# A change to a kernel

A Trainium2 kernel in raw Bass. Each change is traced through the code before it is run; then its result is given, and at the end why.

## The inputs

From the reference program:

~~~python
kernel_name = 'mk_dlrm_tower_d1_rec_r8_456d15'
~~~

The reference program's inputs, by name, type and shape:

~~~text
dense_ctx: float32 [2048, 16]
ids: int32 [2048, 39]
tbl_0: float32 [1000, 16]
tbl_1: float32 [1000, 16]
tbl_2: float32 [12500, 16]
tbl_3: float32 [1000, 16]
tbl_4: float32 [12500, 16]
tbl_5: float32 [1250, 16]
tbl_6: float32 [1000, 16]
tbl_7: float32 [12500, 16]
tbl_8: float32 [1000, 16]
tbl_9: float32 [125000, 16]
tbl_10: float32 [125000, 16]
tbl_11: float32 [12500, 16]
tbl_12: float32 [12500, 16]
tbl_13: float32 [125000, 16]
tbl_14: float32 [125000, 16]
tbl_15: float32 [125000, 16]
tbl_16: float32 [1250, 16]
tbl_17: float32 [1000, 16]
tbl_18: float32 [12500, 16]
tbl_19: float32 [12500, 16]
tbl_20: float32 [1000, 16]
tbl_21: float32 [1250, 16]
tbl_22: float32 [125000, 16]
tbl_23: float32 [1250, 16]
tbl_24: float32 [1250, 16]
tbl_25: float32 [12500, 16]
tbl_26: float32 [1000, 16]
tbl_27: float32 [125000, 16]
tbl_28: float32 [125000, 16]
tbl_29: float32 [1000, 16]
tbl_30: float32 [125000, 16]
tbl_31: float32 [125000, 16]
tbl_32: float32 [1250, 16]
tbl_33: float32 [1250, 16]
tbl_34: float32 [1000, 16]
tbl_35: float32 [125000, 16]
tbl_36: float32 [1000, 16]
tbl_37: float32 [125000, 16]
tbl_38: float32 [1000, 16]
W_top1: float32 [208, 512]
b_top1: float32 [512]
W_top2: float32 [512, 256]
b_top2: float32 [256]
W_top3: float32 [256, 1]
L0_rec_W0: float32 [128, 1521]
L0_rec_b0: float32 [128]
L0_rec_W1: float32 [128, 2496]
L0_rec_b1: float32 [128]
~~~

## The kernel

This version passes the check below. Lines that stand in the diff are not repeated here, as marked.

~~~python
# ... lines 1 to 8 stand in the diff
AX_X = mybir.AxisListType.X
P = 128
B, F, D = 2048, 39, 16
H1, OUT = 64, 128
TILES = B // P
HALVES = 2
DH = D // HALVES
COLS = P * DH
BANK = 512
NBANK = COLS // BANK
# ... lines 19 to 42 stand in the diff
        def ps(name, shape):
            return ctx.enter_context(nc.psum_tensor(name, shape, F32))
        def sem(name):
            return ctx.enter_context(nc.semaphore(name))
# ... lines 47 to 87 stand in the diff
        x_staged = sem("x_staged")
        x_written = [sem(f"x_written{h}") for h in range(HALVES)]
        x_loaded = [sem(f"x_loaded{j}") for j in range(NX)]
# ... lines 91 to 102 stand in the diff
        h2_ready = sem("h2_ready")
# ... lines 104 to 111 stand in the diff
            rows = x_dram[i, h]
            return bass.AP(rows.tensor, rows.offset + base * COLS, [[COLS, F], [step * COLS, GROUPS], [1, COLS]])
        def s_view(i, h, k):
            rows = x_dram[i, h]
            return bass.AP(rows.tensor, rows.offset + k * COLS, [[0, UY], [RX * COLS, VX], [1, COLS]])
        def t_view(i, h, j):
            rows = y_dram[i, h]
# ... lines 119 to 127 stand in the diff
            def write_x(i):
# ... lines 129 to 143 stand in the diff
                sp.dma_start(y_dram[i, h], l0_out[0:H1, h, :]).then_inc(y_written[h], 16)
            def load_t(i, h):
                sp.wait_ge(y_written[h], 16 * (i + 1))
                for j in range(RY):
                    sp.dma_start(t_tiles[:, h, j, :], t_view(i, h, j)).then_inc(t_loaded[h][j], 16)
# ... lines 149 to 189 stand in the diff
                pool.wait_ge(x_transposed, i * HALVES)
                gather(i)
        @block.tensor
        def _(pe):
            emb_v = emb[:].rearrange("p (f d) -> p f d", d=D)
            def transpose_x(i):
                pe.wait_ge(gathered, (i + 1) * (16 * F))
                pe.sem_inc(transpose_begun, 1)
                for h in range(HALVES):
                    for d in range(DH):
# ... lines 200 to 243 stand in the diff
                    for kt, feat in enumerate((feat_a, feat_b)):
                        last = nc.tensor.matmul(head_banks[m], wt1_sb[:, kt, m * P:(m + 1) * P], feat[:, cols],
                                                start=(kt == 0), stop=(kt == 1))
                    last.then_inc(h1_summed, 1)
            def head2(q):
                pe.wait_ge(h1_ready, M1 * (q + 1))
                for m in range(M2):
                    if q > 0:
                        pe.wait_ge(h2_ready, M2 * (q - 1) + m + 1)
                    for kt in range(M1):
                        last = nc.tensor.matmul(head_banks[M1 + m], wt2_sb[:, kt, m * P:(m + 1) * P],
                                                h1_sb[:, q % 2, kt, :], start=(kt == 0), stop=(kt == M1 - 1))
# ... lines 256 to 273 stand in the diff
                if 1 <= q <= QB:
                    head2(q - 1)
                if q >= 2:
                    head3(q - 2)
        @block.scalar
        def _(act):
# ... lines 280 to 314 stand in the diff
                for m in range(M1):
                    act.wait_ge(h1_summed, M1 * q + m + 1)
                    nc.scalar.activation(h1_sb[:, q % 2, m, :], head_banks[m], ACT.Relu,
                                         bias=bt1_sb[:, m:m + 1]).then_inc(h1_ready, 1)
            def take2(q):
                if q >= 2:
                    act.wait_ge(y_summed, q - 1)
                for m in range(M2):
                    act.wait_ge(h2_summed, M2 * q + m + 1)
                    nc.scalar.activation(h2_sb[:, q % 2, m, :], head_banks[M1 + m], ACT.Relu,
                                         bias=bt2_sb[:, m:m + 1]).then_inc(h2_ready, 1)
            for q in range(QB + 1):
                if q < QB:
                    take1(q)
                if q >= 1:
# ... lines 330 to 358 stand in the diff
                nc.vector.tensor_reduce(feat_b[H1:P, bass.ds(i * P, P)], rows, AX_X, ALU.add).then_inc(reduced0, 1)
            def reduce1(i):
# ... lines 361 to 384 stand in the diff
                nc.vector.tensor_copy(y_sb[:, q * BANK:(q + 1) * BANK],
                                      head_banks[M1 + M2][0:1, :]).then_inc(y_ready, 1)
def shifts(j, r):
# ... lines 388 to 397 stand in the diff
                    continue
                seen.add((min(h, m), max(h, m)))
                forward[r * GROUPS + g, n] = h * F + m
                if h != m:
                    backward[r * GROUPS + g, n] = m * F + h
# ... lines 403 to 413 stand in the diff
def rows_or_zero(w, place):
    laid = np.zeros(place.shape + (w.shape[0],), w.dtype)
    laid[place >= 0] = w.T[place[place >= 0]]
    return laid
def kernel(**inputs):
    import concourse.bacc as bacc
# ... lines 420 to 436 stand in the diff
        "wt2": a["W_top2"].reshape(M1, P, HID2).transpose(1, 0, 2),
        "bt2": a["b_top2"].reshape(M2, P).T,
        "wt3": a["W_top3"].reshape(M2, P).T,
        "ident": np.eye(P, dtype=np.float32),
    }
    arrays |= {f"tbl_{f}": a[f"tbl_{f}"] for f in range(F)}
    arrays = {f"in_{name}": np.ascontiguousarray(x) for name, x in arrays.items()}
    nc = bacc.Bacc("TRN2", target_bir_lowering=False, num_devices=1)
# ... lines 445 to 451 stand in the diff
    return result.results[0]["out_y"]
~~~

## The check

Each version is built for the chip and then run in the instruction-level simulator with its race detector on. The run must end, and the outputs must be finite and agree with the reference within bounds. A version can fail by a data race, a semaphore race, a deadlock, NaN or inf, wrong values, a read of memory that it has not written, or a refusal by the build. The simulator fills memory that was never written with NaN and refuses most reads of bytes that still belong to an earlier tile.

## Change 1, to the kernel above

~~~diff
--- before.py
+++ after.py
@@ -1,8 +1,10 @@
+from collections import namedtuple
 from contextlib import ExitStack
 import concourse.bass as bass
 import numpy as np
 from concourse import mybir
 F32 = mybir.dt.float32
+F32R = mybir.dt.float32r
 I32 = mybir.dt.int32
 ALU = mybir.AluOpType
 ACT = mybir.ActivationFunctionType
@@ -19,24 +21,40 @@
 GROUPS = 3
 P0 = GROUPS * F
 SHIFT_BASE_STEP = [(0, 0), (35, 5), (4, 22), (0, 5), (28, 0)]
-PAIRS = [(0, 1), (0, 3), (0, 2), (1, 2), (1, 4), (3, 4), (2, 4)]
 NX = len(SHIFT_BASE_STEP)
-N0 = len(PAIRS)
 XROWS = max(b + s * (GROUPS - 1) for b, s in SHIFT_BASE_STEP) + F
 COPIES = [(at, min(F, XROWS - at)) for at in range(0, XROWS, F)]
 RY, RX, UY, VX = 4, 5, 16, 8
-N1 = RY * RX
-NZ = 6
-REDUCE_AT = 10
+STEPS0 = [(None, [(0, 2), (1, 2)]), (None, [(1, 4), (2, 4)]), ([(3, 4)], [(0, 1), (0, 3)])]
+STEPS1 = [([(k, 0), (k, 1)], [(k, 2), (k, 3)]) for k in range(RX)]
+REDUCE_AT = 2
+NPLAIN = NSPLIT = 2
 HID1, HID2 = 512, 256
 M1, M2 = HID1 // P, HID2 // P
 QB = B // BANK
-BASE = N0
-PER_TILE = 2 * (N0 + N1)
-AT_L0_ODD, AT_L1_EVEN, AT_L0_EVEN, AT_L1_ODD = 0, N0, N0 + N1, 2 * N0 + N1
-AT_L1_LAST = N0 + N1
-assert PER_TILE % NZ == 0
-def interaction_kernel(nc, *, dense_t, ids, tables, w0a, w0b, b0, w1, b1, wt1, bt1, wt2, bt2, wt3, ident, out):
+TILES_PER_Q = TILES // QB
+Count = namedtuple("Count", "units plains splits")
+def size(steps):
+    splits = sum(split is not None for split, _ in steps)
+    return Count(len(steps) + splits, len(steps), splits)
+def plus(*counts):
+    return Count(*(sum(column) for column in zip(*counts)))
+C0, C1 = size(STEPS0), size(STEPS1)
+PROLOGUE = Count(0, 0, 0)
+L0_ODD = C0
+L1_EVEN = plus(C0, C0)
+L0_EVEN = L1_LAST = plus(C0, C0, C1)
+L1_ODD = plus(C0, C0, C1, C0)
+PER_TILE = plus(C0, C0, C1, C1)
+assert PER_TILE.plains % NPLAIN == 0 and PER_TILE.splits % NSPLIT == 0
+def before(i, turn):
+    return Count(*(i * per + at for per, at in zip(PER_TILE, turn)))
+def products_of(steps, split):
+    return [pair for step in steps for pair in (step[0] if split else step[1]) or ()]
+PLAIN0, SPLIT0 = products_of(STEPS0, False), products_of(STEPS0, True)
+PLAIN1, SPLIT1 = products_of(STEPS1, False), products_of(STEPS1, True)
+def interaction_kernel(nc, *, dense_t, ids, tables, w0_plain, w0_split, b0, w1_plain, w1_split, b1,
+                       wt1, bt1, wt2, bt2, wt3, ident, out):
     with ExitStack() as ctx:
         def sb(name, shape, dt=F32):
             return ctx.enter_context(nc.sbuf_tensor(name, shape, dt))
@@ -47,41 +65,55 @@
         x_dram = nc.dram_tensor("x_rows", [TILES, HALVES, XROWS, COLS], F32, kind="Internal").ap()
         y_dram = nc.dram_tensor("y_rows", [TILES, HALVES, H1, COLS], F32, kind="Internal").ap()
         ident_sb = sb("ident_sb", [P, P])
-        ids_all = sb("ids_all", [P, TILES * F], I32)
         ids_now = sb("ids_now", [P, F], I32)
         emb = sb("emb", [P, F * D])
-        x_stage = sb("x_stage", [F, HALVES, COLS])
+        x_stage = sb("x_stage", [P, COLS])
         x_tiles = sb("x_tiles", [P0, NX, COLS])
         s_tiles = sb("s_tiles", [P, HALVES, RX, COLS])
         t_tiles = sb("t_tiles", [P, HALVES, RY, COLS])
-        z_ring = sb("z_ring", [P, NZ, COLS])
+        plain_ring = sb("plain_ring", [P, NPLAIN, 2, COLS])
+        split_whole = sb("split_whole", [P, 2, COLS])
+        high_ring = sb("high_ring", [P, NSPLIT, 2, COLS], F32R)
+        low_ring = sb("low_ring", [P, NSPLIT, 2, COLS], F32R)
         l0_out = sb("l0_out", [P, HALVES, COLS])
         l1_out = sb("l1_out", [P, HALVES, COLS])
-        w0_sb = sb("w0_sb", [P0, N0 * OUT])
-        w0b_sb = sb("w0b_sb", [P0, N0 * OUT])
-        w1_sb = sb("w1_sb", [P, N1, OUT])
+        w0_sb = sb("w0_sb", [P0, len(PLAIN0), OUT])
+        w0_high = sb("w0_high", [P0, len(SPLIT0), OUT], F32R)
+        w0_low = sb("w0_low", [P0, len(SPLIT0), OUT], F32R)
+        w1_sb = sb("w1_sb", [P, len(PLAIN1), OUT])
+        w1_high = sb("w1_high", [P, len(SPLIT1), OUT], F32R)
+        w1_low = sb("w1_low", [P, len(SPLIT1), OUT], F32R)
         b0_sb = sb("b0_sb", [P, 1])
         b1_sb = sb("b1_sb", [P, 1])
         feat_a = sb("feat_a", [P, B])
         feat_b = sb("feat_b", [P, B])
-        wt1_sb = sb("wt1_sb", [P, 2, HID1])
-        wt2_sb = sb("wt2_sb", [P, M1, HID2])
         wt3_sb = sb("wt3_sb", [P, M2])
         bt1_sb = sb("bt1_sb", [P, M1])
         bt2_sb = sb("bt2_sb", [P, M2])
-        h1_sb = z_ring[:, 0:4, :].rearrange("p (b m) (q c) -> p b (m q) c", b=2, c=BANK)
-        h2_sb = z_ring[:, 4:6, :].rearrange("p b (m c) -> p b m c", c=BANK)
-        y_sb = sb("y_sb", [1, B])
+        w0_plain_in = plain_ring[0:P0, 0, :, :].rearrange("p a c -> p (a c)")[:, 0:2 * len(PLAIN0) * OUT]
+        w0_plain_in = w0_plain_in.rearrange("p (o n c) -> p o n c", o=2, c=OUT)
+        w0_split_in = plain_ring[0:P0, 1, :, :].rearrange("p a c -> p (a c)")[:, 0:2 * len(SPLIT0) * OUT]
+        w0_split_in = w0_split_in.rearrange("p (o n c) -> p o n c", o=2, c=OUT)
+        w1_split_in = l1_out[:].rearrange("p a c -> p (a c)")[:, 0:len(SPLIT1) * OUT]
+        w1_split_in = w1_split_in.rearrange("p (n c) -> p n c", c=OUT)
+        wt1_sb = s_tiles[:, 0, 0, :].rearrange("p (a c) -> p a c", c=HID1)
+        wt2_sb = s_tiles[:, 0, 1, :].rearrange("p (a c) -> p a c", c=HID2)
+        h1_sb = plain_ring[:].rearrange("p b m (q c) -> p b (m q) c", c=BANK)
+        h2_sb = split_whole[:].rearrange("p b (m c) -> p b m c", c=BANK)
+        y_sb = l1_out[0:1, :, :].rearrange("p a c -> p (a c)")
         ps_x = ps("ps_x", [P, HALVES, COLS])
         ps_0 = ps("ps_0", [P, COLS])
         ps_1 = ps("ps_1", [P, COLS])
+        head_banks = [acc[:, q * BANK:(q + 1) * BANK]
+                      for acc in (ps_x[:, 0, :], ps_x[:, 1, :], ps_0, ps_1) for q in range(2)]
         consts_in = sem("consts_in")
         ids_in = sem("ids_in")
-        ids_copied = sem("ids_copied")
         gathered = sem("gathered")
         gather_begun = sem("gather_begun")
         transpose_begun = sem("transpose_begun")
-        w0_summed = sem("w0_summed")
+        weights_summed = sem("weights_summed")
+        weights_high = sem("weights_high")
+        weights_split = sem("weights_split")
         feat_zeroed = sem("feat_zeroed")
         dense_in = sem("dense_in")
         x_transposed = sem("x_transposed")
@@ -91,12 +123,16 @@
         s_loaded = [[sem(f"s_loaded{h}_{k}") for k in range(RX)] for h in range(HALVES)]
         t_loaded = [[sem(f"t_loaded{h}_{j}") for j in range(RY)] for h in range(HALVES)]
         y_written = [sem(f"y_written{h}") for h in range(HALVES)]
-        products_formed = sem("products_formed")
-        products_used = sem("products_used")
+        units_formed = sem("units_formed")
+        highs_formed = sem("highs_formed")
+        lows_formed = sem("lows_formed")
+        plains_used = sem("plains_used")
+        splits_used = sem("splits_used")
         l0_evacuated = sem("l0_evacuated")
         l1_evacuated = sem("l1_evacuated")
         reduced0 = sem("reduced0")
         reduced1 = sem("reduced1")
+        head_weights_in = sem("head_weights_in")
         h1_summed = sem("h1_summed")
         h1_ready = sem("h1_ready")
         h2_summed = sem("h2_summed")
@@ -104,8 +140,10 @@
         y_summed = sem("y_summed")
         y_ready = sem("y_ready")
         y_out = sem("y_out")
-        CONSTS = 11
-        head_banks = [acc[:, q * BANK:(q + 1) * BANK] for acc in (ps_0, ps_1, ps_x[:, 0, :], ps_x[:, 1, :]) for q in range(2)]
+        consts = ((ident_sb, ident), (w0_plain_in, w0_plain), (w0_split_in, w0_split), (b0_sb, b0),
+                  (w1_split_in, w1_split), (w1_sb, w1_plain), (b1_sb, b1), (wt3_sb, wt3), (bt1_sb, bt1),
+                  (bt2_sb, bt2))
+        CONSTS_LANDED = 16 * len(consts)
         block = ctx.enter_context(nc.Block())
         def x_view(i, h, j):
             base, step = SHIFT_BASE_STEP[j]
@@ -119,9 +157,7 @@
             return bass.AP(rows.tensor, rows.offset + j * COLS, [[RY * COLS, UY], [0, VX], [1, COLS]])
         @block.sync
         def _(sp):
-            sp.dma_start(ids_all[:], ids).then_inc(ids_in, 16)
-            for dst, src in ((ident_sb, ident), (w0_sb, w0a), (w0b_sb, w0b), (b0_sb, b0), (w1_sb, w1), (b1_sb, b1),
-                             (wt1_sb, wt1), (wt2_sb, wt2), (wt3_sb, wt3), (bt1_sb, bt1), (bt2_sb, bt2)):
+            for dst, src in consts:
                 sp.dma_start(dst[:], src).then_inc(consts_in, 16)
             sp.wait_ge(feat_zeroed, 1)
             sp.dma_start(feat_b[0:D, :], dense_t).then_inc(dense_in, 16)
@@ -129,15 +165,16 @@
                 for h in range(HALVES):
                     sp.wait_ge(x_staged, 2 * i + h + 1)
                     for at, count in COPIES:
-                        sp.dma_start(x_dram[i, h, at:at + count], x_stage[0:count, h, :]).then_inc(x_written[h], 16)
+                        sp.dma_start(x_dram[i, h, at:at + count], x_stage[h * 64:h * 64 + count, :])\
+                            .then_inc(x_written[h], 16)
             def load_x(i, h):
                 sp.wait_ge(x_written[h], 16 * len(COPIES) * (i + 1))
-                for j in range(NX):
+                for j in (2, 0, 1, 4, 3):
                     sp.dma_start(x_tiles[:, j, :], x_view(i, h, j)).then_inc(x_loaded[j], 16)
-            def load_s(i, h, free_from=None):
+            def load_s(i, h, turn=None):
                 for k in range(RX):
-                    if free_from is not None:
-                        sp.wait_ge(products_formed, free_from + RY * (k + 1))
+                    if turn is not None:
+                        sp.wait_ge(units_formed, turn.units + 2 * (k + 1))
                     sp.dma_start(s_tiles[:, h, k, :], s_view(i, h, k)).then_inc(s_loaded[h][k], 16)
             def write_y(i, h):
                 sp.wait_ge(l0_evacuated, 2 * i + h + 1)
@@ -149,41 +186,42 @@
             write_x(0)
             load_x(0, 0)
             load_s(0, 0)
-            sp.wait_ge(products_formed, BASE)
+            sp.wait_ge(units_formed, C0.units)
             load_x(0, 1)
-            load_s(0, 1)
             write_y(0, 0)
             load_t(0, 0)
+            load_s(0, 1)
             write_y(0, 1)
             load_t(0, 1)
             with sp.Fori(0, TILES - 1) as i:
-                base = i * PER_TILE + BASE
                 write_x(i + 1)
-                sp.wait_ge(products_formed, base + AT_L1_EVEN)
+                sp.wait_ge(units_formed, before(i, L1_EVEN).units)
                 load_x(i + 1, 0)
-                load_s(i + 1, 0, base + AT_L1_EVEN)
+                load_s(i + 1, 0, before(i, L1_EVEN))
                 write_y(i + 1, 0)
                 load_t(i + 1, 0)
-                sp.wait_ge(products_formed, base + AT_L1_ODD)
+                sp.wait_ge(units_formed, before(i, L1_ODD).units)
                 load_x(i + 1, 1)
-                load_s(i + 1, 1, base + AT_L1_ODD)
+                load_s(i + 1, 1, before(i, L1_ODD))
                 write_y(i + 1, 1)
                 load_t(i + 1, 1)
+            sp.wait_ge(units_formed, before(TILES - 1, L1_LAST).units)
+            sp.dma_start(wt1_sb, wt1).then_inc(head_weights_in, 16)
+            sp.dma_start(wt2_sb, wt2).then_inc(head_weights_in, 16)
             sp.wait_ge(y_ready, QB)
-            sp.dma_start(out.rearrange("b o -> o b"), y_sb[:]).then_inc(y_out, 16)
+            sp.dma_start(out.rearrange("b o -> o b"), y_sb).then_inc(y_out, 16)
             sp.wait_ge(y_out, 16)
         @block.gpsimd
         def _(pool):
             def gather(i):
-                nc.gpsimd.tensor_copy(ids_now[:], ids_all[:, bass.ds(i * F, F)]).then_inc(ids_copied, 1)
-                pool.wait_ge(ids_copied, i + 1)
+                pool.dma_start(ids_now[:], ids[i]).then_inc(ids_in, 16)
+                pool.wait_ge(ids_in, (i + 1) * 16)
                 pool.sem_inc(gather_begun, 1)
                 for f in range(F):
                     nc.gpsimd.indirect_dma_start(
                         out=emb[:, f * D:(f + 1) * D], out_offset=None, in_=tables[f],
                         in_offset=bass.IndirectOffsetOnAxis(ap=ids_now[:, f:f + 1], axis=0),
                     ).then_inc(gathered, 16)
-            pool.wait_ge(ids_in, 16)
             gather(0)
             with pool.Fori(1, TILES) as i:
                 pool.wait_ge(gathered, i * (16 * F))
@@ -200,44 +238,69 @@
                         last = nc.tensor.transpose(ps_x[0:F, h, d * P:(d + 1) * P], emb_v[:, :, h * DH + d],
                                                    ident_sb[:])
                     last.then_inc(x_transposed, 1)
-            def products(acc, weights, rows, start, count, slot):
-                for n in range(count):
-                    pe.wait_ge(products_formed, start + (n + 1))
+            def plain(acc, weights, unit, slot, rows, first, last):
+                for n in range(len(unit)):
                     for q in range(COLS // BANK):
                         cols = slice(q * BANK, (q + 1) * BANK)
-                        last = nc.tensor.matmul(acc[:, cols], weights(n), z_ring[0:rows, (slot + n) % NZ, cols],
-                                                start=(n == 0), stop=(n == count - 1))
-                    last.then_inc(products_used, 1)
-            def layer0(start, slot):
-                products(ps_0, lambda n: w0_sb[:, n * OUT:(n + 1) * OUT], P0, start, N0, slot)
-            def layer1(start, slot):
-                products(ps_1, lambda n: w1_sb[:, n, :], P, start, N1, slot)
-            pe.wait_ge(consts_in, 16 * CONSTS)
+                        mm = nc.tensor.matmul(acc[:, cols], weights[:, n, :], plain_ring[0:rows, slot, n, cols],
+                                              start=(first and n == 0), stop=(last and n == len(unit) - 1))
+                mm.then_inc(plains_used, 1)
+            def split(acc, high, low, unit, slot, rows, last):
+                for n in range(len(unit)):
+                    passes = ((high, high_ring), (low, high_ring), (high, low_ring))
+                    for m, (weights, ring) in enumerate(passes):
+                        for q in range(COLS // BANK):
+                            cols = slice(q * BANK, (q + 1) * BANK)
+                            mm = nc.tensor.matmul(acc[:, cols], weights[:, n, :], ring[0:rows, slot, n, cols],
+                                                  start=False, stop=(last and n == len(unit) - 1 and m == 2))
+                mm.then_inc(splits_used, 1)
+            def layer(acc, steps, rows, whole, high, low, done, turn):
+                at = at_split = plains = splits = units = 0
+                for step, (split_unit, plain_unit) in enumerate(steps):
+                    end = step == len(steps) - 1
+                    units += 1 if split_unit is None else 2
+                    pe.wait_ge(units_formed, done.units + units)
+                    plain(acc, whole[:, at:at + len(plain_unit), :], plain_unit, (turn.plains + plains) % NPLAIN,
+                          rows, step == 0, end and split_unit is None)
+                    at += len(plain_unit)
+                    plains += 1
+                    if split_unit is not None:
+                        pe.wait_ge(lows_formed, done.splits + (splits + 1))
+                        cut = slice(at_split, at_split + len(split_unit))
+                        split(acc, high[:, cut, :], low[:, cut, :], split_unit, (turn.splits + splits) % NSPLIT,
+                              rows, end)
+                        at_split += len(split_unit)
+                        splits += 1
+            def layer0(i, turn):
+                layer(ps_0, STEPS0, P0, w0_sb, w0_high, w0_low, before(i, turn), turn)
+            def layer1(i, turn):
+                layer(ps_1, STEPS1, P, w1_sb, w1_high, w1_low, before(i, turn), turn)
+            pe.wait_ge(consts_in, CONSTS_LANDED)
             transpose_x(0)
-            pe.wait_ge(w0_summed, 1)
-            layer0(0, 0)
+            pe.wait_ge(weights_split, 2)
+            layer0(0, PROLOGUE)
             with pe.Fori(0, TILES - 1) as i:
-                base = i * PER_TILE + BASE
+                pe.wait_ge(l0_evacuated, i * HALVES + 1)
+                layer0(i, L0_ODD)
                 pe.wait_ge(x_staged, (i + 1) * HALVES)
                 transpose_x(i + 1)
-                pe.wait_ge(l0_evacuated, i * HALVES + 1)
-                layer0(base + AT_L0_ODD, BASE + AT_L0_ODD)
                 pe.wait_ge(l1_evacuated, i * HALVES + 1)
-                layer1(base + AT_L1_EVEN, BASE + AT_L1_EVEN)
+                layer1(i, L1_EVEN)
                 pe.wait_ge(l0_evacuated, i * HALVES + 2)
-                layer0(base + AT_L0_EVEN, BASE + AT_L0_EVEN)
+                layer0(i, L0_EVEN)
                 pe.wait_ge(l1_evacuated, i * HALVES + 2)
-                layer1(base + AT_L1_ODD, BASE + AT_L1_ODD)
+                layer1(i, L1_ODD)
             i = TILES - 1
-            base = i * PER_TILE + BASE
             pe.wait_ge(l0_evacuated, i * HALVES + 1)
-            layer0(base + AT_L0_ODD, BASE + AT_L0_ODD)
+            layer0(i, L0_ODD)
             pe.wait_ge(l1_evacuated, i * HALVES + 1)
-            layer1(base + AT_L1_EVEN, BASE + AT_L1_EVEN)
+            layer1(i, L1_EVEN)
             pe.wait_ge(l1_evacuated, i * HALVES + 2)
-            layer1(base + AT_L1_LAST, BASE + AT_L1_LAST)
+            layer1(i, L1_LAST)
             def head1(q):
                 cols = slice(q * BANK, (q + 1) * BANK)
+                pe.wait_ge(reduced0, TILES_PER_Q * (q + 1))
+                pe.wait_ge(reduced1, TILES_PER_Q * (q + 1) + 1)
                 for m in range(M1):
                     if q > 0:
                         pe.wait_ge(h1_ready, M1 * (q - 1) + m + 1)
@@ -256,18 +319,18 @@
                     last.then_inc(h2_summed, 1)
             def head3(q):
                 pe.wait_ge(h2_ready, M2 * (q + 1))
-                if q > 0:
+                if q == 0:
+                    pe.wait_ge(l1_evacuated, TILES * HALVES + 1)
+                else:
                     pe.wait_ge(y_ready, q)
                 for kt in range(M2):
                     last = nc.tensor.matmul(head_banks[M1 + M2][0:1, :], wt3_sb[:, kt:kt + 1],
                                             h2_sb[:, q % 2, kt, :], start=(kt == 0), stop=(kt == M2 - 1))
                 last.then_inc(y_summed, 1)
             pe.wait_ge(dense_in, 16)
-            pe.wait_ge(reduced0, TILES)
-            pe.wait_ge(reduced1, TILES)
+            pe.wait_ge(head_weights_in, 32)
+            pe.wait_ge(x_staged, TILES * HALVES)
             pe.wait_ge(l0_evacuated, TILES * HALVES)
-            pe.wait_ge(l1_evacuated, TILES * HALVES + 1)
-            pe.wait_ge(x_staged, TILES * HALVES)
             for q in range(QB + 2):
                 if q < QB:
                     head1(q)
@@ -280,35 +343,77 @@
             def stage_x(i):
                 for h in range(HALVES):
                     act.wait_ge(x_transposed, i * HALVES + h + 1)
-                    nc.scalar.activation(x_stage[:, h, :], ps_x[0:F, h, :], ACT.Copy).then_inc(x_staged, 1)
-            def evacuate0(h, used):
-                act.wait_ge(products_used, used)
+                    nc.scalar.activation(x_stage[h * 64:h * 64 + F, :], ps_x[0:F, h, :], ACT.Copy)\
+                        .then_inc(x_staged, 1)
+            def high(steps, rows, done, turn, which):
+                unit = [split for split, _ in steps if split is not None][which]
+                formed = 0
+                for split, _ in [step for step in steps]:
+                    formed += 1
+                    if split is not None:
+                        if which == 0:
+                            break
+                        which -= 1
+                        formed += 1
+                order = [split for split, _ in steps if split is not None].index(unit)
+                act.wait_ge(units_formed, done.units + formed)
+                if not isinstance(done.splits, int) or done.splits + order >= NSPLIT:
+                    act.wait_ge(splits_used, done.splits + (order + 1 - NSPLIT))
+                n = len(unit)
+                nc.scalar.activation(high_ring[0:rows, (turn.splits + order) % NSPLIT, 0:n, :],
+                                     split_whole[0:rows, 0:n, :], ACT.Copy).then_inc(highs_formed, 1)
+            def highs0(i, turn):
+                for which in range(C0.splits):
+                    high(STEPS0, P0, before(i, turn), turn, which)
+            def high1(i, turn, which):
+                high(STEPS1, P, before(i, turn), turn, which)
+            def evacuate0(i, h, turn):
+                done = before(i, turn)
+                act.wait_ge(splits_used, done.splits + C0.splits)
                 nc.scalar.activation(l0_out[:, h, :], ps_0[:], ACT.Relu, bias=b0_sb[:]).then_inc(l0_evacuated, 1)
-            def evacuate1(h, used):
-                act.wait_ge(products_used, used)
+            def evacuate1(i, h, turn):
+                done = before(i, turn)
+                act.wait_ge(splits_used, done.splits + C1.splits)
                 nc.scalar.activation(l1_out[:, h, :], ps_1[:], ACT.Relu, bias=b1_sb[:]).then_inc(l1_evacuated, 1)
             act.sem_inc(l1_evacuated, 1)
-            act.wait_ge(consts_in, 16 * CONSTS)
+            act.wait_ge(consts_in, CONSTS_LANDED)
+            nc.scalar.activation(w1_high[:], w1_split_in, ACT.Copy).then_inc(weights_high, 1)
+            act.wait_ge(weights_summed, 2)
+            nc.scalar.activation(w0_high[:], w0_split_in[:, 0, :, :], ACT.Copy).then_inc(weights_high, 1)
             stage_x(0)
-            evacuate0(0, BASE)
+            highs0(0, PROLOGUE)
+            evacuate0(0, 0, PROLOGUE)
             with act.Fori(0, TILES - 1) as i:
-                base = i * PER_TILE + BASE
+                highs0(i, L0_ODD)
+                high1(i, L1_EVEN, 0)
+                evacuate0(i, 1, L0_ODD)
                 for h in range(HALVES):
                     act.wait_ge(x_written[h], (i + 1) * (16 * len(COPIES)))
                 stage_x(i + 1)
-                evacuate0(1, base + AT_L0_ODD + N0)
-                evacuate1(0, base + AT_L1_EVEN + N1)
+                for which in range(1, C1.splits):
+                    high1(i, L1_EVEN, which)
+                act.wait_ge(reduced1, i + 1)
+                evacuate1(i, 0, L1_EVEN)
+                highs0(i, L0_EVEN)
+                high1(i, L1_ODD, 0)
                 act.wait_ge(y_written[0], (i + 1) * 16)
                 act.wait_ge(reduced0, i + 1)
-                evacuate0(0, base + AT_L0_EVEN + N0)
-                evacuate1(1, base + AT_L1_ODD + N1)
+                evacuate0(i, 0, L0_EVEN)
+                for which in range(1, C1.splits):
+                    high1(i, L1_ODD, which)
+                evacuate1(i, 1, L1_ODD)
                 act.wait_ge(y_written[1], (i + 1) * 16)
-                act.wait_ge(reduced1, i + 1)
             i = TILES - 1
-            base = i * PER_TILE + BASE
-            evacuate0(1, base + AT_L0_ODD + N0)
-            evacuate1(0, base + AT_L1_EVEN + N1)
-            evacuate1(1, base + AT_L1_LAST + N1)
+            highs0(i, L0_ODD)
+            high1(i, L1_EVEN, 0)
+            evacuate0(i, 1, L0_ODD)
+            for which in range(1, C1.splits):
+                high1(i, L1_EVEN, which)
+            act.wait_ge(reduced1, i + 1)
+            evacuate1(i, 0, L1_EVEN)
+            for which in range(C1.splits):
+                high1(i, L1_LAST, which)
+            evacuate1(i, 1, L1_LAST)
             def take1(q):
                 if q >= 2:
                     act.wait_ge(h2_summed, M2 * (q - 1))
@@ -330,29 +435,54 @@
                     take2(q - 1)
         @block.vector
         def _(dve):
-            def layer0(start, slot, i, h):
-                ready = set()
-                for n, (a, b) in enumerate(PAIRS):
-                    for j in (a, b):
-                        if j not in ready:
-                            dve.wait_ge(x_loaded[j], (i * HALVES + h + 1) * 16)
-                            ready.add(j)
-                    form(z_ring[0:P0, (slot + n) % NZ, :], x_tiles[:, a, :], x_tiles[:, b, :], start, n)
-            def form(z, a, b, start, n):
-                if not isinstance(start, int) or start + n >= NZ:
-                    dve.wait_ge(products_used, start + (n + 1 - NZ))
-                nc.vector.tensor_tensor(z, a, b, ALU.mult).then_inc(products_formed, 1)
-            def layer1(start, slot, i, h, reductions=()):
-                for n in range(N1):
-                    k, j = divmod(n, RY)
-                    if j == 0:
-                        dve.wait_ge(s_loaded[h][k], (i + 1) * 16)
-                    if k == 0:
-                        dve.wait_ge(t_loaded[h][j], (i + 1) * 16)
-                    form(z_ring[:, (slot + n) % NZ, :], s_tiles[:, h, k, :], t_tiles[:, h, j, :], start, n)
-                    if n == REDUCE_AT:
-                        for reduce in reductions:
-                            reduce()
+            def form(out, unit, left, right, done):
+                def operand(tiles, indices):
+                    if len(set(indices)) == 1:
+                        one = tiles[:, indices[0], :].unsqueeze(1)
+                        return one if len(indices) == 1 else one.broadcast_to([one.shape[0], 2, COLS])
+                    return tiles[:, indices[0]:indices[1] + 1:indices[1] - indices[0], :]
+                nc.vector.tensor_tensor(out[:, 0:len(unit), :], operand(left, [a for a, _ in unit]),
+                                        operand(right, [b for _, b in unit]), ALU.mult).then_inc(units_formed, 1)
+            def layer(steps, rows, left, right, done, turn, arrived, between=None):
+                plains = splits = 0
+                for step, (split_unit, plain_unit) in enumerate(steps):
+                    if split_unit is not None:
+                        arrived(split_unit)
+                        if not isinstance(done.splits, int) or done.splits + splits >= 1:
+                            dve.wait_ge(lows_formed, done.splits + splits)
+                        form(split_whole[0:rows], split_unit, left, right, done)
+                    arrived(plain_unit)
+                    if not isinstance(done.plains, int) or done.plains + plains >= NPLAIN:
+                        dve.wait_ge(plains_used, done.plains + (plains + 1 - NPLAIN))
+                    form(plain_ring[0:rows, (turn.plains + plains) % NPLAIN], plain_unit, left, right, done)
+                    plains += 1
+                    if split_unit is not None:
+                        n = len(split_unit)
+                        slot = (turn.splits + splits) % NSPLIT
+                        splits += 1
+                        dve.wait_ge(highs_formed, done.splits + splits)
+                        nc.vector.tensor_tensor(low_ring[0:rows, slot, 0:n, :], split_whole[0:rows, 0:n, :],
+                                                high_ring[0:rows, slot, 0:n, :].bitcast(F32),
+                                                ALU.subtract).then_inc(lows_formed, 1)
+                    if step == REDUCE_AT and between is not None:
+                        between()
+            def layer0(i, turn, tile, h):
+                waited = set()
+                def arrived(unit):
+                    for j in sorted({j for pair in unit for j in pair} - waited):
+                        dve.wait_ge(x_loaded[j], (tile * HALVES + h + 1) * 16)
+                        waited.add(j)
+                layer(STEPS0, P0, x_tiles, x_tiles, before(i, turn), turn, arrived)
+            def layer1(i, turn, h, between=None):
+                waited = set()
+                def arrived(unit):
+                    for k, j in unit:
+                        if ("s", k) not in waited:
+                            dve.wait_ge(s_loaded[h][k], (i + 1) * 16)
+                        if ("t", j) not in waited:
+                            dve.wait_ge(t_loaded[h][j], (i + 1) * 16)
+                        waited.update((("s", k), ("t", j)))
+                layer(STEPS1, P, s_tiles[:, h], t_tiles[:, h], before(i, turn), turn, arrived, between)
             def reduce0(i):
                 dve.wait_ge(l0_evacuated, (i + 1) * HALVES)
                 rows = l0_out[H1:P, :, :].rearrange("p h (d b) -> p b (h d)", b=P)
@@ -361,24 +491,35 @@
                 dve.wait_ge(l1_evacuated, (i + 1) * HALVES + 1)
                 rows = l1_out[:].rearrange("p h (d b) -> p b (h d)", b=P)
                 nc.vector.tensor_reduce(feat_a[:, bass.ds(i * P, P)], rows, AX_X, ALU.add).then_inc(reduced1, 1)
-            def batch_tile(i, reductions):
-                base = i * PER_TILE + BASE
-                layer0(base + AT_L0_ODD, BASE + AT_L0_ODD, i, 1)
-                layer1(base + AT_L1_EVEN, BASE + AT_L1_EVEN, i, 0, reductions)
-                layer0(base + AT_L0_EVEN, BASE + AT_L0_EVEN, i + 1, 0)
-                layer1(base + AT_L1_ODD, BASE + AT_L1_ODD, i, 1)
+            def reduce_both(i):
+                reduce1(i - 1)
+                reduce0(i)
+            def batch_tile(i, between):
+                layer0(i, L0_ODD, i, 1)
+                layer1(i, L1_EVEN, 0, between)
+                layer0(i, L0_EVEN, i + 1, 0)
+                layer1(i, L1_ODD, 1)
             nc.vector.memset(feat_b[0:H1, :], 0.0).then_inc(feat_zeroed, 1)
-            dve.wait_ge(consts_in, 16 * CONSTS)
-            nc.vector.tensor_tensor(w0_sb[:], w0_sb[:], w0b_sb[:], ALU.add).then_inc(w0_summed, 1)
-            layer0(0, 0, 0, 0)
-            batch_tile(0, [lambda: reduce0(0)])
+            dve.wait_ge(consts_in, CONSTS_LANDED)
+            nc.vector.tensor_tensor(w0_sb[:], w0_plain_in[:, 0], w0_plain_in[:, 1], ALU.add).then_inc(weights_summed, 1)
+            nc.vector.tensor_tensor(w0_split_in[:, 0], w0_split_in[:, 0], w0_split_in[:, 1],
+                                    ALU.add).then_inc(weights_summed, 1)
+            dve.wait_ge(weights_high, 1)
+            nc.vector.tensor_tensor(w1_low[:], w1_split_in, w1_high[:].bitcast(F32), ALU.subtract)\
+                .then_inc(weights_split, 1)
+            dve.wait_ge(weights_high, 2)
+            nc.vector.tensor_tensor(w0_low[:], w0_split_in[:, 0], w0_high[:].bitcast(F32), ALU.subtract)\
+                .then_inc(weights_split, 1)
+            dve.wait_ge(weights_split, 2)
+            dve.sem_inc(reduced1, 1)
+            layer0(0, PROLOGUE, 0, 0)
+            batch_tile(0, lambda: reduce0(0))
             with dve.Fori(1, TILES - 1) as i:
-                batch_tile(i, [lambda: reduce1(i - 1), lambda: reduce0(i)])
+                batch_tile(i, lambda: reduce_both(i))
             i = TILES - 1
-            base = i * PER_TILE + BASE
-            layer0(base + AT_L0_ODD, BASE + AT_L0_ODD, i, 1)
-            layer1(base + AT_L1_EVEN, BASE + AT_L1_EVEN, i, 0, [lambda: reduce1(i - 1), lambda: reduce0(i)])
-            layer1(base + AT_L1_LAST, BASE + AT_L1_LAST, i, 1)
+            layer0(i, L0_ODD, i, 1)
+            layer1(i, L1_EVEN, 0, lambda: reduce_both(i))
+            layer1(i, L1_LAST, 1)
             reduce1(i)
             for q in range(QB):
                 dve.wait_ge(y_summed, q + 1)
@@ -388,10 +529,11 @@
     base, step = SHIFT_BASE_STEP[j]
     return [(r + base + step * g) % F for g in range(GROUPS)]
 def layer0_rows():
-    forward = np.full((P0, N0), -1)
-    backward = np.full((P0, N0), -1)
+    pairs = PLAIN0 + SPLIT0
+    forward = np.full((P0, len(pairs)), -1)
+    backward = np.full((P0, len(pairs)), -1)
     seen = set()
-    for n, (a, b) in enumerate(PAIRS):
+    for n, (a, b) in enumerate(pairs):
         for r in range(F):
             for g, (h, m) in enumerate(zip(shifts(a, r), shifts(b, r))):
                 if (min(h, m), max(h, m)) in seen:
@@ -403,11 +545,11 @@
     assert len(seen) == F * (F + 1) // 2
     return forward, backward
 def layer1_rows():
-    place = np.full((P, N1), -1)
+    pairs = PLAIN1 + SPLIT1
+    place = np.full((P, len(pairs)), -1)
     for p in range(P):
         u, v = divmod(p, VX)
-        for n in range(N1):
-            k, j = divmod(n, RY)
+        for n, (k, j) in enumerate(pairs):
             if RX * v + k < F:
                 place[p, n] = (RY * u + j) * F + RX * v + k
     return place
@@ -420,17 +562,20 @@
     from concourse.bass_utils import run_bass_kernel_spmd
     a = {name: np.asarray(x) for name, x in inputs.items()}
     forward, backward = layer0_rows()
+    w0 = np.stack([rows_or_zero(a["L0_rec_W0"], place) for place in (forward, backward)], axis=1)
+    w1 = rows_or_zero(a["L0_rec_W1"], layer1_rows())
     w_top1 = np.zeros((P, 2, HID1), a["W_top1"].dtype)
     w_top1[:, 0] = a["W_top1"][H1:H1 + OUT]
     w_top1[0:D, 1] = a["W_top1"][H1 + OUT:]
     w_top1[H1:, 1] = a["W_top1"][0:H1]
     arrays = {
         "dense_t": a["dense_ctx"].T,
-        "ids": a["ids"].reshape(TILES, P, F).transpose(1, 0, 2).reshape(P, TILES * F),
-        "w0a": rows_or_zero(a["L0_rec_W0"], forward).reshape(P0, N0 * OUT),
-        "w0b": rows_or_zero(a["L0_rec_W0"], backward).reshape(P0, N0 * OUT),
+        "ids": a["ids"].reshape(TILES, P, F),
+        "w0_plain": w0[:, :, :len(PLAIN0)],
+        "w0_split": w0[:, :, len(PLAIN0):],
         "b0": a["L0_rec_b0"].reshape(P, 1),
-        "w1": rows_or_zero(a["L0_rec_W1"], layer1_rows()),
+        "w1_plain": w1[:, :len(PLAIN1)],
+        "w1_split": w1[:, len(PLAIN1):],
         "b1": a["L0_rec_b1"].reshape(P, 1),
         "wt1": w_top1,
         "bt1": a["b_top1"].reshape(M1, P).T,
@@ -445,7 +590,7 @@
     aps = {name: nc.dram_tensor(name, x.shape, mybir.dt.from_np(x.dtype), kind="ExternalInput").ap()
            for name, x in arrays.items()}
     out = nc.dram_tensor("out_y", (B, 1), F32, kind="ExternalOutput").ap()
-    names = ("dense_t", "ids", "w0a", "w0b", "b0", "w1", "b1", "wt1", "bt1", "wt2", "bt2", "wt3", "ident")
+    names = ("dense_t", "ids", "w0_plain", "w0_split", "b0", "w1_plain", "w1_split", "b1", "wt1", "bt1", "wt2", "bt2", "wt3", "ident")
     interaction_kernel(nc, tables=[aps[f"in_tbl_{f}"] for f in range(F)], out=out,
                        **{name: aps[f"in_{name}"] for name in names})
     result = run_bass_kernel_spmd(nc, [arrays], core_ids=[0])
~~~

### Trace

1. Hunks in order.
 - Header: adds `F32R`, replaces `PAIRS` with `STEPS0`/`STEPS1`, and adds `Count` arithmetic.
 - Allocations: `ids_all`, `z_ring`, `w0b_sb`, `y_sb`, `wt1_sb`, `wt2_sb` go. `plain_ring`, `split_whole`, `high_ring`, `low_ring` and high/low weights come; several names become views. `head_banks` is reordered.
 - Semaphores: `units_formed`, `highs_formed`, `lows_formed`, `plains_used`, `splits_used`, three weight semaphores, `head_weights_in`.
 - Sync: constants, `x_stage` at partitions 0/64, `load_x` order, late head weights, `y_sb` out.
 - Pool: a DMA of `ids[i]`.
 - PE: `plain`, `split`, `layer`, and head waits.
 - ACT: `high`, evacuations, and `reduced1` moved.
 - DVE: paired products, low parts, reductions.
 - Host: weight layouts.

2. Does SBUF fit? Bytes per partition: 512+156+2496+4096+20480+40960+32768 = 101468. Rings 16384+8192+16384+16384 give 158812. l0/l1 outputs give 175196. w0 parts 3072+512+512 give 179292; w1 parts 3×5120 give 194652; biases and features 8+16384 give 211044; small head tensors give 211076. The limit is about 208 KiB, some 212,800, so about 1,700 bytes remain. PSUM is still 8 KiB + 4 + 4, all eight banks.

3. Counts. `STEPS0` gives C0=(4,3,1) and `STEPS1` gives C1=(10,5,5). Turns: L0_ODD (4,3,1), L1_EVEN (8,6,2), L0_EVEN=L1_LAST (18,11,7), L1_ODD (22,14,8). PER_TILE=(28,16,12), even in plains and splits. The end of L1_ODD is (32,19,13), which is the next tile's L0_ODD. Slots therefore stay static and agree.

4. Layer 0 pairs: the six plain pairs plus (3,4) are the same seven as before, so coverage by the seen-set is unchanged. Host `w0` is [117,2,7,128], cut at 6, matching `[P0,2,6,128]` and `[P0,2,1,128]`. Layer 1 cuts 20 into 10+10 in `PLAIN1+SPLIT1` order. The view sizes 1536, 256 and 1280 floats fit in 2048.

5. Setup order. DVE sums the w0 weights (`weights_summed` 2). ACT forms `w1_high`, waits 2, then forms `w0_high`. DVE waits `weights_high` 1 and 2 and subtracts. PE waits `weights_split` 2, which covers `w0_sb` through DVE→ACT→DVE. Could the first product overwrite `w0_plain_in` or `w0_split_in` in `plain_ring` too soon? `dve.wait_ge(weights_split, 2)` precedes `layer0`, and ACT's read is covered by `weights_high` 2.

6. Operands. (0,1),(0,3) gives a broadcast tile 0 and slice 1:4:2, tiles 1 and 3. (1,4),(2,4) gives 1:3:1 and broadcast 4. Layer 1 gives broadcast `s` and `t` 0:2 or 2:4. ACT writes `x_stage` from PSUM 0:39 to partitions 64:103, and copy sources use the same base. The F32R matmuls have F32R on both sides, produced by ACT and DVE. high·high + low·high + high·low loses only low·low, which is tiny.

7. Split slots. In `high` for `STEPS0`, formed=3: plain, plain, split. DVE does form it third. For `STEPS1`, order k gives 2k+1, also right. ACT waits `splits_used >= done+order-1`, which frees the slot two back; at i=0 L0_ODD this is ≥0, and split index 1 has an unused slot. DVE rewrites `split_whole` only after `lows_formed` reaches all earlier splits, which implies the highs. PE waits `lows_formed`, implying the high part as well.

8. Plain slots. Prologue step 2 is index 2, and waits `plains_used >= 1`. L0_ODD at tile 0 has plains 3 and waits ≥2. PE step waits at 1, 2, 4 units match. Both layers end in a split with stop, so the evacuation waits on `splits_used` (prologue 1, L0_ODD 12i+2, EVEN 12i+7, L0_EVEN 12i+8, ODD 12i+13) cover the last matmul.

9. Is there a cycle? Sync prologue: x(0,0), s, wait 4 units, x(0,1), y(0,0), t. ACT at i: highs0, the first EVEN high, `evacuate0(i,1)`. That EVEN unit needs s/t of half 0, loaded before sync waits for the odd evacuation, so it proceeds. PE transposes i+1 after L0_ODD, before ACT's `stage_x`. DVE at EVEN step 2 waits for `l0_evacuated` 2i+2, already queued ahead on ACT, then ACT's `reduced1` wait is met. Middle tile 7: before `evacuate1(7,0)`, ACT needs `reduced1` 8 = initial 1 + reductions 0..6; `reduce1(6)` is the seventh. Last tile: L1_LAST starts at 438 units, and its highs follow EVEN's evacuation. No cycle appears.

10. Tile reuse. `load_s` waits two units per k; `load_t` follows the last one. x half 0 reload waits 28i+8, half 1 waits 28i+22. `l0_out` keeps its `y_written` and `reduced0` waits. `l1_out` half 0 is protected by `reduced1`, half 1 follows it on ACT. Pool replaces `ids_now` only after the earlier gathers' full count and waits 16(i+1) before reading it.

11. Head. The weights enter `s_tiles[:,0,0:2]` after 28·15+18=438 units, when EVEN has read them all. Banks: h1 uses `ps_x` (wait `x_staged` 32), h2 uses `ps_0` (`l0_evacuated` 32), y uses `ps_1` (`l1_evacuated` 33=1+32). `head1(3)` waits 16 and 17. `h1_sb` and `h2_sb` reuse rings whose readers ACT has seen finish through the last `splits_used` wait.

12. Does `y_sb`, now `l1_out[0:1]`, clobber what `reduce1(15)` reads? `head3(0)` follows `head1(2)`, which proves only `reduced1` 13, so y_summed 1 does not prove the last reduction finished. Both accesses are on DVE, though, the read first and the write later. The Trainium skill's page on VectorE says the next op does not start until the pipe empties, and its warning concerns reading fresh writes. The TensorE page calls the queue strict FIFO. This is a write after an earlier read, so the order holds; a detector stricter than the queue remains a small risk. ACT's writes of `l1_out` are covered by `reduce1`'s own wait for 33.

13. Forecast: counts, slots and aliases close. The riskiest new access is the `tensor_copy` into `y_sb` over `l1_out`, closed by `reduce1(i)` standing ahead of it in the same DVE queue. A pass is expected, with a race report on that access as the main alternative.

Verdict before the run: it passes the check (chance of passing: 77 in 100).

### Result

The version failed with a data race.

~~~text
RaceCondition: Single-core race (core 0)
WRITE(l1_out) without proper synchronization with prior op READ(l1_out) which is DVE instruction #677, but this WRITE is only synchronized with DVE instructions through #676.
Prior Instruction I-1955 : DVE TensorReduce wait:S[l1_evacuated]>=33 out=[dt.float32@feat_a_set+1920:[[2048, 128], [1, 128]]] in=[dt.float32@l1_out_set:[[2048, 128], [1, 128], [128, 16]]] op=AluOpType.add axis=AxisListType.X  update:S[reduced1]++1
Current Instruction I-1957 : DVE TensorCopy wait:S[y_summed]>=1 out=[dt.float32@l1_out_set:[[2048, 1], [1, 512]]] in=[dt.float32@ps_1_set:[[1024, 1], [1, 512]]]  update:S[y_ready]++1
~~~

## Trying a fix

The message sets I-1957, the first `tensor_copy` into `y_sb`, against I-1955, the `reduce1(15)` read of `l1_out`: DVE instruction #677, where the write is ordered only through #676. Change 1 made `y_sb` a view of `l1_out[0:1]`. Step 12 saw the pair but took queue order for completion. The copy's wait, `y_summed` >= 1, comes from `head3(0)`, behind `head1(2)`, which asks `reduced1` >= 13: the initial 1 plus `reduce1(0)` to `reduce1(11)`. Nothing counts the sixteenth reduction. A repair can let DVE see `reduced1` reach 1 + 16 = 17 before its first copy. A wait straight after `reduce1(i)` does so and keeps the alias; one wait serves all four copies. The other printed DVE rewrites of a DVE-read buffer have waits.

~~~diff
--- before.py
+++ after.py
@@ -522,4 +522,5 @@
             layer1(i, L1_LAST, 1)
             reduce1(i)
+            dve.wait_ge(reduced1, TILES + 1)
             for q in range(QB):
                 dve.wait_ge(y_summed, q + 1)
~~~

Only completed reductions and the initial increment bring `reduced1` to 17, so every copy is ordered after the last read of `l1_out`. The wait cannot deadlock: `reduce1(15)` needs only `l1_evacuated` 33, which ACT reaches before the head. No memory is added. The remaining risk is a fault hidden behind the first copy, in the later head steps, the output DMA, or the values from the split F32R products; those paths trace clean, so a pass is likely. Chance of passing: 88 in 100.

The patched version passed the check.

The run confirms that a count of 17 ahead of the copies removes the reported race; the patched version was not run on a chip. The patch cures the fault with a real edge, keeps the alias and moves no other work. "Nothing counts the sixteenth reduction" goes too far: `head1(3)` waits for 17, ahead of `head3(1)`, so only the first copy lacked that cover.

## Why change 1 failed

The rule comes from the message: the checker does not take DVE program order as ordering a write after an earlier DVE read; a wait or an explicit drain must cover the read. Before the change `y_sb` was its own tensor, and PE waited for `reduced1` to reach `TILES` ahead of all head work.

Harm on a chip is not settled. The Trainium skill's TensorE page calls the DVE queue strict FIFO, yet its VectorE page says the DRAIN is no visibility fence and an op that is not held starts earlier. The stale cases measured there are reads after writes, not this write after a read.

The trace in hindsight. Step 12 went wrong. It found the exact pair and the value 13, then closed it with "This is a write after an earlier read, so the order holds". It took program order on DVE as enough, and a detector stricter than the queue as only a small risk. It also took from the VectorE page that the next op waits for an empty pipe, leaving out the page's sentence that an op which is not held starts earlier.

Printed code pointed the other way. In setup DVE reads `w0_split_in`, a view of `plain_ring`, then waits on its own increments with `dve.wait_ge(weights_split, 2)` before `layer0` overwrites the ring. Step 5 quoted that line as the closure of the same kind of hazard. No matching wait on `reduced1` stood between `reduce1(i)` and the first copy until the patched version added one.

Step 13 carried the error into the forecast, though it named a race report on this access as the main alternative. The recount of the space total 211076, the turns and 438 units agrees with the trace.

To carry over. When a change turns a separate output buffer into a view of one that the same engine has just read, look for a semaphore path from that last read to the first write. This checker does not accept DVE queue order as that path.
